# A change to a kernel

A Trainium2 kernel in raw Bass. Each change is traced through the code before it is run; then its result is given, and at the end why.

## The inputs

From the reference program:

~~~python
kernel_name = 'mk_xattn_seq_d1_seqx_r8_8bf6b4'
~~~

The reference program's inputs, by name, type and shape:

~~~text
x: float32 [8, 256, 256]
ctx_2048: float32 [8, 1601, 256]
mask_BxS2_bf1: bool [8, 1601]
L0_xattn_Wq: float32 [256, 256]
L0_xattn_Wk: float32 [256, 256]
L0_xattn_Wv: float32 [256, 256]
L0_xattn_Wo: float32 [256, 256]
L0_xattn_ln_gamma: float32 [256]
L0_xattn_ln_beta: float32 [256]
L0_xattn_gate: float32 [1]
~~~

## The kernel

This version passes the check below. Parts that the changes do not touch are left out, as marked.

~~~python
import struct
from contextlib import ExitStack
import numpy as np
import concourse.bass as bass
from concourse import mybir
ALU = mybir.AluOpType
ACT = mybir.ActivationFunctionType
AX = mybir.AxisListType
F32 = mybir.dt.float32
BF16 = mybir.dt.bfloat16
U8 = mybir.dt.uint8
F32R = mybir.dt.float32r
P = 128
B, T, S, D = 8, 256, 1601, 256
HEADS, HD = 16, 16
SCALE = HD ** -0.5
EPS = 1e-5
MASKED = -1e30
TC = T // P
DC = D // P
SC = -(-S // P)
SPAD = SC * P
SLAST = S - (SC - 1) * P
QUAD = 4
QUADS = HEADS // QUAD
STEPS = QUADS * SC
PARTS = 2
NEGS = 3
TILE = P // 2
PAIRS = HEADS // 2
NEG_ROW = 2 * HD
MASK_ROW = NEG_ROW + NEGS
LOW_ROW = MASK_ROW + 1
ALL_ROWS = LOW_ROW + HD
K_ROWS = ((0, 0), (HD, 0), (LOW_ROW, 1))
Q_ROWS = ((0, 0), (HD, 1), (LOW_ROW, 0))
PIECES = 4
S_EVEN = S + S % 2
CUTS = [min(2 * -(-S_EVEN * p // (2 * PIECES)), S) for p in range(PIECES + 1)]
FINDS = QUAD * TC * PIECES
LINKS = 5
PROBS = 4
WHOLE = 3
DMA = 16
AUDIO_DMAS = -(-SC // 4)
KHALF = 2
LEAD = 18
SEARCHES = sorted(
    ((SC * q - LEAD + n * SC // FINDS) % STEPS, q, n, (SC * q - LEAD + n * SC // FINDS < 0) * 1)
    for q in range(QUADS) for n in range(FINDS)
)
SEARCHES.sort(key=lambda f: (f[0], f[3], f[1], f[2]))
LAST_SEARCH = max(s for s, q, n, d in SEARCHES if q == QUADS - 1 and d == 0)
SIDES = {
    1: "XT0 XT1", 3: "O3- QT0", 5: "XT2 XT3", 7: "A0- XT4", 9: "XT5 QP0", 11: "QP1 M1", 13: "XT6 K0",
    15: "K1", 17: "O0 K2", 19: "K3", 21: "F0-", 23: "M2 F1-",
    25: "V0 V1", 27: "V2 V3", 29: "O1 V4", 31: "V5 V6", 33: "V7", 35: "V8", 37: "M3 V9",
    39: "K4", 41: "K5", 43: "O2 K6", 45: "K7", 47: "V10", 49: "M0 V11", 51: "V12",
}
def batch_ahead(name):
    if name.endswith("-"):
        return -1
    return 0 if name in ("O0", "O1", "O2", "M1", "M2", "M3") else 1
UNITS = [(step, name.strip("-").rstrip("0123456789"), int(name.strip("-").lstrip("XTKVQPOAFM")), batch_ahead(name))
         for step, names in sorted(SIDES.items()) for name in names.split()]
FIRST_STEP = {"QT": 0, "QP": 0, "V": 20}
def first_step(unit):
    return min(FIRST_STEP.get(unit[1], STEPS), unit[0])
FIRST_UNITS = sorted((at for at, u in enumerate(UNITS) if u[3] == 1), key=lambda at: first_step(UNITS[at]))
PER = {k: sum(u[1] == k for u in UNITS) for k in {u[1] for u in UNITS}}
HIGH_BY_ACT = 4
STATS_FROM = 20
EPS_STEP = STATS_FROM + SC + 1
REFINE_STEP = EPS_STEP + 2
MIXES = {}
for k in range(STEPS):
    straddles = k % 2 == 1 and k % SC == 0
    MIXES.setdefault((k - k % 2 + (4 if straddles else 2)) % STEPS, []).append(k)
MIXED_COPY = {2 * -(-SC * (q + 1) // 2) % STEPS: q for q in range(QUADS)}
SCORE_BANKS, FOUND_BANKS, SIDE_BANKS = 2, 3, 2
HALVES = 2 * STEPS
PE_ORDER = "fAfBf"
QUAD_DMAS = QUAD * len(K_ROWS) + 2
Q_DMAS = 2 * len(Q_ROWS)
def first_slot(at):
    return FIRST_UNITS.index(at) % (SIDE_BANKS + SCORE_BANKS)
def last_first_unit(slot, at=None):
    before = FIRST_UNITS if at is None else FIRST_UNITS[:FIRST_UNITS.index(at)]
    return [first for first in before if first_slot(first) == slot][-1:]
def last_use(entries, at, banks, b):
    for back in range(0, 2):
        for n in range(at - 1 if back == 0 else len(entries) - 1, -1, -1):
            if n % banks == at % banks and 0 <= b - back + entries[n][3] < B:
                return n, -back
    return None
def xattn_kernel(nc, x, ctx, mask, wq, wk, wv, wo, gamma, beta, gate, out):
    with ExitStack() as stack:
        def sb(name, shape, dt=F32):
            return stack.enter_context(nc.sbuf_tensor(name, shape, dt))
        def ps(name, shape, dt=F32):
            return stack.enter_context(nc.psum_tensor(name, shape, dt))
        def sem(name):
            return stack.enter_context(nc.semaphore(name))
        q_scratch = nc.dram_tensor("q_scratch", (PARTS, KHALF, P, T), F32, kind="Internal").ap()
        bias_scratch = nc.dram_tensor("bias_scratch", (B, SPAD), F32, kind="Internal").ap()
        scores = ps("scores", [P, SCORE_BANKS, 2 * T])
        found = ps("found", [P, FOUND_BANKS, 512])
# ... lines 108 to 111 left out
        v_rows = sb("v_rows", [P, 2, SC, HEADS, HD + 1])
        probs = sb("probs", [P, PROBS, QUAD * T])
        audio = sb("audio", [P, SC, D])
        audio_hi = sb("audio_hi", [P, DC, S_EVEN], F32R)
        audio_lo = sb("audio_lo", [P, DC, S_EVEN], F32R)
# ... lines 117 to 123 left out
        w_hi = sb("w_hi", [P, 2, DC, D], F32R)
        w_lo = sb("w_lo", [P, 2, DC, D], F32R)
# ... lines 126 to 135 left out
        mask_t = sb("mask_t", [P, SC, B])
# ... lines 137 to 154 left out
        taken = {k: sem(f"taken_{k}") for k in [*PER, "W", "MT"]}
        scores_full = sem("scores_full")
        probs_ready = sem("probs_ready")
# ... lines 158 to 201 left out
        gate_ready = sem("gate_ready")
        def wait(eng, semaphore, value):
            if value <= 0:
                return
            eng.wait_ge(semaphore, value)
        def exists(b):
            return 0 <= b < B
        def run_batches(eng, body):
            for b in range(-1, B + 1):
                body(b)
        def side_units(b, k):
            def step(u):
                return first_step(u) if b == -1 else u[0]
            units = [(u[1], u[2], b + u[3], at) for at, u in enumerate(UNITS) if step(u) == k and 0 <= b + u[3] < B]
            return sorted(units, key=lambda u: FIRST_UNITS.index(u[3])) if b == -1 else units
        def is_first(n, at):
            return n == 0 and UNITS[at][3] == 1
        def side_bank(at, n):
            if not is_first(n, at):
                return sides[:, at % SIDE_BANKS, :]
            slot = first_slot(at)
            return sides[:, slot, :] if slot < SIDE_BANKS else scores[:, slot - SIDE_BANKS, :]
        def searches(b, k):
            return [(b + d, q, n, at) for at, (s, q, n, d) in enumerate(SEARCHES)
                    if s == k and 0 <= b + d < B]
        def find_of(n):
            par, piece, c, pair = 1 - n % 2, n // 2 % PIECES, n // (2 * PIECES) % TC, n // (2 * PIECES * TC)
            return 2 * pair + par, c, piece
        def row_tiles(b, k):
            found_first = [find_of(n)[0] % 2 for _, _, n, _ in searches(b, k)][:1] or [1]
            return (1 - found_first[0], found_first[0])
        def audio_places(index):
            group, i = divmod(index, DC)
            whole = audio_t[:, index % WHOLE, :]
            if index < PER["XT"] - 1:
                return whole, (slice(0, P), i, slice(4 * P * group, 4 * P * (group + 1)))
            return (whole[:, 0:DC * SLAST].rearrange("p (i s) -> p i s", i=DC),
                    (slice(0, P), slice(0, DC), slice(P * (SC - 1), S)))
        def split_audio(engine, index):
            whole, where = audio_places(index)
            engine.tensor_tensor(audio_lo[where], whole, audio_hi[where].bitcast(F32),
                                 ALU.subtract).then_inc(audio_low, 1)
        def project(out, stationary, moving):
            products = [(i, a, b) for i in range(DC) for a, b in ((0, 0), (0, 1), (1, 0))]
            for at, (i, a, b) in enumerate(products):
                mm = nc.tensor.matmul(out, stationary(a, i), moving(b, i),
                                      start=(at == 0), stop=(at == len(products) - 1))
            return mm
        def weight_bank(n):
            return (found[:, 1, :], found[:, 2, :], scores[:, 0, :], scores[:, 1, :])[n]
        def normalise(engine, c):
            engine.tensor_scalar(audio[:, c, :], audio[:, c, :], mean_var[:, c, 0:1], rstd[:, c:c + 1],
                                 ALU.subtract, ALU.mult).then_inc(normed, 1)
        block = stack.enter_context(nc.Block())
        def load_audio(sp, b, groups=range(AUDIO_DMAS)):
            wait(sp, full["XT"], PER["XT"] * b)
            for g in groups:
                if g < AUDIO_DMAS - 1:
                    sp.dma_start(audio[:, 4 * g:4 * g + 4, :],
                                 ctx[b, 4 * P * g:4 * P * (g + 1), :].rearrange("(c p) d -> p c d", p=P))\
                      .then_inc(audio_in[g], DMA)
                else:
                    if b == 0:
                        sp.wait_ge(audio_pad, 1)
                    sp.dma_start(audio[0:SLAST, SC - 1, :], ctx[b, (SC - 1) * P:S, :])\
                      .then_inc(audio_in[g], DMA)
        def load_text(sp, b):
            wait(sp, full["QT"], b)
            sp.dma_start(text[:, :, :], x[b].rearrange("(c p) d -> p c d", p=P)).then_inc(text_in, DMA)
        @block.sync
        def _(sp):
            def load_weight(n):
                sp.dma_start(w_in[:, n], (wk, wv, wq, wo)[n].rearrange("(c p) d -> p c d", p=P))\
                  .then_inc(w_loaded[n], DMA)
# ... lines 276 to 284 left out
            def load_q(n):
                wait(sp, taken["QP"], PER["QP"] * (n + 1))
                wait(sp, q_in, DMA * Q_DMAS * n)
                sp.dma_start(q_scratch.rearrange("a h r t -> r a h t"),
                             q_parts[:, :, :].rearrange("r a (h t) -> r a h t", h=KHALF).bitcast(F32))\
                  .then_inc(q_stored, DMA)
                wait(sp, q_stored, DMA * (n + 1))
                wait(sp, scores_full, HALVES * (n - 1))
                if n == 0:
                    sp.wait_ge(pool_ready, 1)
# ... lines 295 to 300 left out
            def load_k(n, q):
                wait(sp, taken["K"], PER["K"] * n + PIECES * (q // 2 + 1))
                wait(sp, scores_full, HALVES * (n - 1) + 2 * SC * (q + 1))
                if n == 0:
                    sp.wait_ge(ones_ready, q + 1)
# ... lines 306 to 318 left out
            def body(b):
                if exists(b):
                    load_k(b, QUADS - 1)
                if exists(b + 2):
                    load_text(sp, b + 2)
                    load_audio(sp, b + 2)
                if exists(b + 1):
                    load_q(b + 1)
                    load_k(b + 1, 0)
                if exists(b - 1):
                    wait(sp, taken["F"], PER["F"] * b)
                    sp.dma_start(out[b - 1].rearrange("(c p) d -> p c d", p=P), result[:, :, :])\
                      .then_inc(stored, DMA)
                if exists(b):
                    wait(sp, taken["F"], PER["F"] * b)
                    sp.dma_start(residual[:, :, :], x[b].rearrange("(c p) d -> p c d", p=P))\
                      .then_inc(residual_in, DMA)
                if exists(b + 1):
                    for q in range(1, QUADS - 1):
                        load_k(b + 1, q)
# ... lines 339 to 341 left out
        def _(pe):
            pe.wait_ge(ident_ready, 1)
            def transpose_weight(n):
                pe.wait_ge(w_loaded[n], DMA)
                for i in range(DC):
                    for o in range(DC):
                        mm = nc.tensor.transpose(weight_bank(n)[:, D * i + P * o:D * i + P * (o + 1)],
                                                 w_in[:, n, o, P * i:P * (i + 1)], ident[:, :])
                mm.then_inc(full["W"], 1)
            transpose_weight(2)
            def later_setup():
                for n in (0, 1, 3):
                    transpose_weight(n)
                pe.wait_ge(mask_f_ready, 1)
                for c in range(SC):
                    mm = nc.tensor.transpose(found[:, 0, B * c:B * (c + 1)], mask_f[:, P * c:P * (c + 1)],
                                             ident[0:B, 0:B])
                mm.then_inc(full["MT"], 1)
                pe.wait_ge(ident_bf_ready, 1)
                pe.wait_ge(dve_ready, 1)
            def free_first(at):
                _, kind, index, _ = UNITS[at]
                pe.wait_ge(taken[kind], index + 1)
            def free_side(b, at):
                if b == -1:
                    slot = first_slot(at)
                    for last in last_first_unit(slot, at):
                        free_first(last)
                    if slot == SIDE_BANKS + 1:
                        pe.wait_ge(taken["W"], 4)
                    return
                last = last_use(UNITS, at, SIDE_BANKS, b)
                if b == 0 and (last is None or last[1] < 0):
                    for first in last_first_unit(at % SIDE_BANKS):
                        free_first(first)
                elif last is not None:
                    _, kind, index, d = UNITS[last[0]]
                    pe.wait_ge(taken[kind], PER[kind] * (b + last[1] + d) + index + 1)
            def unit(kind, index, n, at):
                side = side_bank(at, n)
                if kind == "V":
                    c, rows = index, P if index < SC - 1 else SLAST
                    mm = project(side[0:rows, 0:D],
                                 lambda part, i: (audio_hi, audio_lo)[part][:, i, P * c:P * c + rows],
                                 lambda part, i: (w_hi, w_lo)[part][:, 1, i, :])
                elif kind == "K":
                    half, piece = divmod(index, PIECES)
                    lo, hi = CUTS[piece], CUTS[piece + 1] + CUTS[piece + 1] % 2
                    if half == 0:
                        pe.wait_ge(audio_low, PER["XT"] * n + min(DC * -(-hi // (4 * P)), PER["XT"]))
                    if index == 0 and n == 0:
                        pe.wait_ge(w_low, 2)
                        pe.wait_ge(even_pad, 2)
                    mm = project(side[:, 0:hi - lo],
                                 lambda part, i: (w_hi, w_lo)[part][:, 0, i, P * half:P * (half + 1)],
                                 lambda part, i: (audio_hi, audio_lo)[part][:, i, lo:hi])
                elif kind == "XT":
                    if index < PER["XT"] - 1:
                        group, i = divmod(index, DC)
                        pe.wait_ge(normed, SC * n + 4 * group + 4)
                        for c in range(4):
                            mm = nc.tensor.transpose(side[:, P * c:P * (c + 1)],
                                                     audio[:, 4 * group + c, P * i:P * (i + 1)], ident[:, :])
                    else:
                        pe.wait_ge(normed, SC * (n + 1))
                        for i in range(DC):
                            mm = nc.tensor.transpose(side[:, P * i:P * i + SLAST],
                                                     audio[0:SLAST, SC - 1, P * i:P * (i + 1)],
                                                     ident[0:SLAST, 0:SLAST])
# ... lines 411 to 423 left out
                elif kind == "M":
                    pe.wait_ge(max_parts, QUADS * n + index + 1)
                    for m in range(2 * TC):
                        for par in range(2):
# ... lines 428 to 431 left out
                elif kind == "O":
                    pe.wait_ge(mixed_taken, QUADS * n + index + 1)
                    for c in range(TC):
                        mm = nc.tensor.transpose(side[:, P * c:P * (c + 1)],
                                                 mixed_sb[:, P * c:P * (c + 1)], ident[:, :])
                elif kind == "A":
                    pe.wait_ge(taken["O"], QUADS * (n + 1))
                    for i in range(DC):
                        for c in range(TC):
                            m = TC * i + c
                            mm = nc.tensor.transpose(side[:, P * m:P * (m + 1)],
                                                     attn[:, c, P * i:P * (i + 1)], ident[:, :])
                else:
                    pe.wait_ge(taken["A"], n + 1)
                    for i in range(DC):
                        mm = nc.tensor.matmul(side[:, 0:D], attn_t[:, TC * i + index, :],
                                              w_t[:, 1, i, :], start=(i == 0), stop=(i == DC - 1))
                mm.then_inc(full[kind], 1)
            def score(b, k, half):
                q, c = divmod(k, SC)
                at = 2 * k + half
                last = [n for n in range(at - HALVES, at) if n % HALVES % SCORE_BANKS == at % SCORE_BANKS][-1]
                wait(pe, probs_ready, HALVES * b + last + 1)
                if b == 0 and at < SCORE_BANKS:
                    for first in last_first_unit(SIDE_BANKS + at):
                        free_first(first)
                if c == 0 and half == 0:
                    pe.wait_ge(taken["M"], QUADS * b + q + 1)
                first = TILE * row_tiles(b, k)[half]
                for j in range(2):
                    mm = nc.tensor.matmul(scores[:, at % SCORE_BANKS, T * j:T * (j + 1)],
                                          k_rows[first:first + ALL_ROWS, 2 * q + j, P * c:P * (c + 1)],
                                          q_rows[first:first + ALL_ROWS, b % 2, 2 * q + j, :],
                                          start=True, stop=True)
                mm.then_inc(scores_full, 1)
            def find(b, body_b, q, n, at):
                if body_b == -1 and n == 0:
                    pe.wait_ge(taken["MT"], 1)
                if n == 0:
                    pe.wait_ge(quad_in[q], DMA * QUAD_DMAS * (b + 1))
                    pe.wait_ge(q_in, DMA * Q_DMAS * (b + 1))
                    pe.wait_ge(q_cleared, 2 * (b + 1))
                last = last_use(SEARCHES, at, FOUND_BANKS, body_b)
                if last is not None:
                    _, lq, ln, d = SEARCHES[last[0]]
                    pe.wait_ge(found_taken, FINDS * (QUADS * (body_b + last[1] + d) + lq) + ln + 1)
                j, c, piece = find_of(n)
                first, pair = TILE * (j % 2), 2 * q + j // 2
                lo, hi = CUTS[piece], CUTS[piece + 1] + CUTS[piece + 1] % 2
                nc.tensor.matmul(found[:, at % FOUND_BANKS, 0:hi - lo],
                                 q_rows[first:first + ALL_ROWS, b % 2, pair, P * c:P * (c + 1)],
                                 k_rows[first:first + ALL_ROWS, pair, lo:hi], start=True, stop=True)\
                    .then_inc(found_full, 1)
            def mix(b, k):
                q, c = divmod(k, SC)
                pe.wait_ge(probs_ready, HALVES * b + 2 * k + 2)
                if c == 0:
                    wait(pe, mixed_taken, QUADS * b + q)
                if q == 0:
                    pe.wait_ge(taken["V"], SC * b + c + 1)
                if q == 0 and c == 0:
                    pe.wait_ge(v_mask, b + 1)
                tiles = row_tiles(b, k)
                for j in range(QUAD):
                    at = 2 * tiles.index(j % 2) + j // 2
                    mm = nc.tensor.matmul(mixed[32 * j:32 * j + HD + 1, 0:T], v_rows[:, b % 2, c, QUAD * q + j, :],
                                          probs[:, k % PROBS, T * at:T * (at + 1)],
                                          start=(c == 0), stop=(c == SC - 1))
                mm.then_inc(mixed_done, 1)
            def body(b):
                for k in range(STEPS):
                    finds = iter(searches(b, k))
                    for what in PE_ORDER + "f" * FINDS:
                        if what in "AB" and exists(b):
                            score(b, k, "AB".index(what))
                        if what == "f":
                            search = next(finds, None)
                            if search is not None:
                                batch, q, n, at = search
                                find(batch, b, q, n, at)
                    for step in MIXES.get(k, ()):
                        of = b - (k == 0)
                        if exists(of):
                            mix(of, step)
                    for kind, index, n, at in side_units(b, k):
                        free_side(b, at)
                        unit(kind, index, n, at)
                        if b == -1 and kind == "QP" and index == PER["QP"] - 1:
                            later_setup()
            run_batches(pe, body)
        @block.scalar
        def _(act):
            act.dma_start(gamma_c[:, :], gamma.rearrange("(c p) -> p c", p=P),
                          allow_slow_non_contiguous=True).then_inc(consts_in, DMA)
            act.dma_start(beta_c[:, :], beta.rearrange("(c p) -> p c", p=P),
                          allow_slow_non_contiguous=True).then_inc(consts_in, DMA)
            act.dma_start(gate_c[:, :], gate.partition_broadcast(P)).then_inc(consts_in, DMA)
            act.wait_ge(consts_in, 3 * DMA)
            nc.scalar.activation(tanh_gate[:, :], gate_c[:, :], ACT.Tanh).then_inc(gate_ready, 1)
            def take_weight(n, count):
                act.wait_ge(full["W"], count)
                to = w_hi[:, n] if n < 2 else w_t[:, n - 2]
                nc.scalar.activation(to.rearrange("p i o -> p (i o)"), weight_bank(n), ACT.Copy)\
                    .then_inc(taken["W"], 1)
            take_weight(2, 1)
            def later_setup():
                for count, n in enumerate((0, 1, 3)):
                    take_weight(n, count + 2)
                act.wait_ge(mask_in, DMA)
                act.wait_ge(mask_pad, 1)
                nc.scalar.activation(mask_f[:, 0:S], mask_u8[:, :], ACT.Copy).then_inc(mask_f_ready, 1)
                act.wait_ge(mask_f_ready, 1)
                nc.scalar.activation(bias, mask_f[:, :], ACT.Copy, bias=MASKED, scale=-MASKED)\
                    .then_inc(bias_ready, 1)
                act.wait_ge(full["MT"], 1)
                nc.scalar.activation(mask_t[:, :, :].rearrange("p c b -> p (c b)"), found[:, 0, 0:SC * B],
                                     ACT.Copy).then_inc(taken["MT"], 1)
                act.wait_ge(dve_ready, 1)
            def take(kind, index, n, at):
                side = side_bank(at, n)
                if kind == "XT":
                    act.wait_ge(full["XT"], PER["XT"] * n + index + 1)
                    wait(act, audio_low, PER["XT"] * n + max(index + 1 - WHOLE, 0))
                    last_unit = index == PER["XT"] - 1
                    if not last_unit:
                        group, i = divmod(index, DC)
                        spans = [(i, 4 * P * group, 4 * P, 0)]
                    else:
                        spans = [(i, P * (SC - 1), SLAST, P * i) for i in range(DC)]
                    for i, to, width, frm in spans:
                        whole = audio_t[:, index % WHOLE, SLAST * i * last_unit:SLAST * i * last_unit + width]
                        for tile in (whole, audio_hi[:, i, to:to + width])[:2 if n == 0 and index < HIGH_BY_ACT else 1]:
                            last = nc.scalar.activation(tile, side[:, frm:frm + width], ACT.Identity,
                                                        bias=beta_c[:, i:i + 1], scale=gamma_c[:, i:i + 1])
                    last.then_inc(taken["XT"], 1)
                elif kind == "QT":
                    act.wait_ge(full["QT"], n + 1)
                    nc.scalar.activation(text_t[:, :, :].rearrange("p i t -> p (i t)"), side[:, 0:DC * T],
                                         ACT.Copy).then_inc(taken["QT"], 1)
                elif kind == "QP":
                    act.wait_ge(full["QP"], PER["QP"] * n + index + 1)
                    wait(act, q_stored, DMA * n)
                    nc.scalar.activation(q_parts[:, 0, T * index:T * (index + 1)], side[:, 0:T], ACT.Copy, scale=SCALE)\
                        .then_inc(q_high, 1)
                elif kind == "K":
                    half, piece = divmod(index, PIECES)
                    act.wait_ge(full["K"], PER["K"] * n + index + 1)
                    if piece == 0:
                        for q in (2 * (1 - half), 2 * (1 - half) + 1):
                            wait(act, quad_in[q], DMA * QUAD_DMAS * (n + half))
                    lo, hi = CUTS[piece], CUTS[piece + 1]
                    nc.scalar.activation(k_parts[:, 0, lo:hi], side[:, 0:hi - lo], ACT.Copy)\
                        .then_inc(k_high, 1)
                elif kind == "V":
                    act.wait_ge(full["V"], PER["V"] * n + index + 1)
                    if index == 0 and n == 0:
                        act.wait_ge(taken["MT"], 1)
                    if index == 0 and n == 1:
                        act.wait_ge(bias_stored, DMA)
                    if index == 0:
                        wait(act, mixed_done, STEPS * (n - 1))
                    rows = P if index < SC - 1 else SLAST
                    nc.scalar.activation(v_rows[0:rows, n % 2, index, :, 0:HD],
                                         side[0:rows, 0:D].rearrange("p (h d) -> p h d", d=HD),
                                         ACT.Copy, scale=mask_t[0:rows, index, n:n + 1]).then_inc(taken["V"], 1)
                elif kind == "M":
                    act.wait_ge(full["M"], PER["M"] * n + index + 1)
                    for par in range(2):
                        rows = slice(TILE * par + NEG_ROW, TILE * par + NEG_ROW + NEGS)
                        last = nc.scalar.activation(
                            q_rows[rows, n % 2, 2 * index:2 * index + 2, :].rearrange("p h t -> p (h t)"),
                            side[rows, :], ACT.Copy)
                    last.then_inc(taken["M"], 1)
                elif kind == "A":
                    act.wait_ge(full["A"], n + 1)
                    nc.scalar.activation(attn_t[:, :, :].rearrange("p m t -> p (m t)"), side[:, :], ACT.Copy)\
                        .then_inc(taken["A"], 1)
            def body(b):
                for k in range(STEPS):
                    if exists(b):
                        wait(act, mixed_done, STEPS * b + k - PROBS + 1)
                        for half in range(2):
                            at = 2 * k + half
                            act.wait_ge(scores_full, HALVES * b + at + 1)
                            nc.scalar.activation(probs[:, k % PROBS, 2 * T * half:2 * T * (half + 1)],
                                                 scores[:, at % SCORE_BANKS, :], ACT.Exp)\
                                .then_inc(probs_ready, 1)
                    for unit in side_units(b, k):
                        take(*unit)
                        if b == -1 and unit[0] == "QP" and unit[1] == PER["QP"] - 1:
                            later_setup()
            run_batches(act, body)
        @block.vector
        def _(dve):
            nc.vector.memset(mask_f[:, S:SPAD], 0.0).then_inc(mask_pad, 1)
            nc.vector.memset(audio[64:P, SC - 1, :], 0.0).then_inc(audio_pad, 1)
            nc.vector.memset(audio_hi[:, :, S:S_EVEN].bitcast(F32), 0.0).then_inc(even_pad, 1)
            nc.vector.memset(audio_lo[:, :, S:S_EVEN].bitcast(F32), 0.0).then_inc(even_pad, 1)
            nc.vector.memset(mean_var[:, :, :], 1.0)
            nc.vector.memset(minus_half[:, :], -0.5)
            for buf in range(2):
                nc.vector.memset(v_rows[64:P, buf, SC - 1], 0.0)
            nc.vector.memset(mixed[:, :], 0.0).then_inc(dve_ready, 1)
            dve.wait_ge(dve_ready, 1)
            dve.wait_ge(ident_ready, 1)
            nc.vector.tensor_copy(ident_bf[:, :], ident[:, :]).then_inc(ident_bf_ready, 1)
            def search(b, q, n, at):
                quad = QUADS * b + q
                j, c, piece = find_of(n)
                width = CUTS[piece + 1] - CUTS[piece]
                dve.wait_ge(found_full, FINDS * quad + n + 1)
                nc.vector.tensor_reduce(piece_max[:, q % 2, TC * j + c, piece:piece + 1], found[:, at % FOUND_BANKS, 0:width],
                                        AX.X, ALU.max).then_inc(found_taken, 1)
            def split_max(b, q, link):
# ... lines 646 to 651 left out
                if link == 1:
                    wait(dve, full["M"], quad)
                dve.wait_ge(max_chain, (LINKS - 1) * quad + link)
                if link == 1:
# ... lines 656 to 664 left out
            def split_weights():
                for n in range(2):
                    dve.wait_ge(taken["W"], n + 2)
                    nc.vector.tensor_tensor(w_lo[:, n].rearrange("p i o -> p (i o)"), weight_bank(n),
                                            w_hi[:, n].rearrange("p i o -> p (i o)").bitcast(F32),
                                            ALU.subtract).then_inc(w_low, 1)
            def take(kind, index, n, at):
                side = side_bank(at, n)
                if kind == "K":
                    dve.wait_ge(k_high, PER["K"] * n + index + 1)
                    half, piece = divmod(index, PIECES)
                    lo, hi = CUTS[piece], CUTS[piece + 1]
                    nc.vector.tensor_tensor(k_parts[:, 1, lo:hi], side[:, 0:hi - lo],
                                            k_parts[:, 0, lo:hi].bitcast(F32), ALU.subtract)\
                        .then_inc(taken["K"], 1)
                elif kind == "QP":
                    dve.wait_ge(q_high, PER["QP"] * n + index + 1)
                    part = slice(T * index, T * (index + 1))
                    nc.vector.scalar_tensor_tensor(q_parts[:, 1, part], side[:, 0:T], SCALE, q_parts[:, 0, part].bitcast(F32),
                                                   ALU.mult, ALU.subtract).then_inc(taken["QP"], 1)
                elif kind == "O":
                    quad = QUADS * n + index
                    dve.wait_ge(full["O"], quad + 1)
                    sums = side[:, 0:TC * P].rearrange("p (c j e) -> p c j e", c=TC, j=QUAD)
                    nc.vector.reciprocal(inv_sum[:, :, :], sums[:, :, :, HD]).then_inc(inverted, 1)
                    dve.wait_ge(inverted, quad + 1)
                    width = QUAD * HD
                    nc.vector.tensor_tensor(
                        attn[:, :, width * index:width * (index + 1)].rearrange("p c (j d) -> p c j d", j=QUAD),
                        sums[:, :, :, 0:HD],
                        inv_sum[:, :, :].unsqueeze(3).broadcast_to([P, TC, QUAD, HD]),
                        ALU.mult).then_inc(taken["O"], 1)
                elif kind == "XT" and n == 0:
                    dve.wait_ge(taken["XT"], index + 1)
                    if index >= HIGH_BY_ACT:
                        whole, where = audio_places(index)
                        nc.vector.tensor_copy(audio_hi[where], whole).then_inc(first_high, 1)
                        dve.wait_ge(first_high, index - HIGH_BY_ACT + 1)
                    split_audio(nc.vector, index)
                elif kind == "F":
                    dve.wait_ge(full["F"], PER["F"] * n + index + 1)
                    dve.wait_ge(residual_in, DMA * (n + 1))
                    if n == 0:
                        dve.wait_ge(gate_ready, 1)
                    wait(dve, stored, DMA * n)
                    nc.vector.scalar_tensor_tensor(
                        result[:, index, :], side[:, 0:D], tanh_gate[:, 0:1], residual[:, index, :], ALU.mult, ALU.add)\
                        .then_inc(taken["F"], 1)
            def statistics(n, c):
                if c % 4 == 0:
                    dve.wait_ge(audio_in[c // 4], DMA * (n + 1))
                rows = P if c < SC - 1 else SLAST
                nc.vector.bn_stats(bn[0:rows, c, :], audio[0:rows, c, :]).then_inc(stats, 1)
            def aggregate(n, c):
                rows = P if c < SC - 1 else SLAST
                dve.wait_ge(stats, SC * n + c + 1)
                nc.vector.bn_aggr(mean_var[0:rows, c, :], bn[0:rows, c, :]).then_inc(moments, 1)
            def add_eps(n):
                dve.wait_ge(moments, SC * (n + 1))
                nc.vector.tensor_scalar(var_eps[:, :], mean_var[:, :, 1], EPS, None, ALU.add)\
                    .then_inc(eps_added, 1)
# ... lines 726 to 751 left out
            def normalisation(n, k):
# ... lines 753 to 755 left out
                if k == STATS_FROM:
                    wait(dve, normed, SC * n)
                if STATS_FROM <= k < STATS_FROM + SC:
                    pieces.append(lambda: statistics(n, k - STATS_FROM))
# ... lines 760 to 763 left out
                if k in (REFINE_STEP, REFINE_STEP + 1):
                    pieces += [lambda i=i: refine(n, 2 * (k - REFINE_STEP) + i) for i in range(2)]
                return pieces
            first_normalisation()
            def body(b):
                for k in range(STEPS):
                    pieces = normalisation(b + 2, k)
                    for nb, nq, n, at in searches(b, k):
                        search(nb, nq, n, at)
                        if n == FINDS - 1:
                            split_max(nb, nq, 0)
                        elif n < LINKS - 1 and (nb > 0 or nq > 0):
                            split_max(nb - (nq == 0), (nq - 1) % QUADS, n + 1)
                        if pieces:
                            pieces.pop(0)()
                    if b == B - 1 and k == LAST_SEARCH:
                        for link in range(1, LINKS):
                            split_max(b, QUADS - 1, link)
                    for unit in side_units(b, k):
                        take(*unit)
                    if k in MIXED_COPY:
                        of, q = b - (k == 0), MIXED_COPY[k]
                        if exists(of):
                            quad = QUADS * of + q
                            dve.wait_ge(mixed_done, STEPS * of + SC * (q + 1))
                            wait(dve, full["O"], quad)
                            nc.vector.tensor_copy(mixed_sb[:, :], mixed[:, 0:T])\
                                .then_inc(mixed_taken, 1)
                    for piece in pieces:
                        piece()
            run_batches(dve, body)
        @block.gpsimd
        def _(pool):
            nc.gpsimd.memset(ident[:, :], 0.0).then_inc(ident0, 1)
            pool.wait_ge(ident0, 1)
            nc.gpsimd.affine_select(out=ident[:, :], in_=ident[:, :], compare_op=ALU.not_equal, fill=1.0,
                                    base=0, pattern=[[-1, P]], channel_multiplier=1).then_inc(ident_ready, 1)
            pool.wait_ge(ident_ready, 1)
            nc.gpsimd.memset(q_rows[:, :, :, :].rearrange("p a h t -> p (a h t)").bitcast(F32), 1.0)\
                .then_inc(pool_ready, 1)
            pool.wait_ge(pool_ready, 1)
            def clear_negs(n):
                for par in range(2):
                    rows = slice(TILE * par + NEG_ROW, TILE * par + NEG_ROW + NEGS)
                    nc.gpsimd.memset(q_rows[rows, n % 2].rearrange("p h t -> p (h t)").bitcast(F32), 0.0)\
                        .then_inc(q_cleared, 1)
                    pool.wait_ge(q_cleared, 2 * n + par + 1)
            def ones_of_k(q):
                nc.gpsimd.memset(k_rows[:, 2 * q:2 * q + 2, :].rearrange("p h s -> p (h s)").bitcast(F32), 1.0)\
                    .then_inc(ones_ready, 1)
                pool.wait_ge(ones_ready, q + 1)
            clear_negs(0)
            ones_of_k(0)
            def power(n):
                pool.wait_ge(eps_added, n + 1)
                nc.gpsimd.tensor_tensor(rstd0[:, :], var_eps[:, :], minus_half[:, :], ALU.pow)\
                    .then_inc(powered, 1)
            def mask_columns(n):
                if n == 1:
                    pool.wait_ge(bias_stored, DMA)
                wait(pool, mixed_done, STEPS * (n - 1))
                nc.gpsimd.tensor_copy(v_rows[:, n % 2, :, :, HD],
                                      mask_t[:, :, n:n + 1].broadcast_to([P, SC, HEADS])).then_inc(v_mask, 1)
            def body(b):
                n = b + 1
                if exists(n) and n > 0:
                    wait(pool, scores_full, HALVES * (n - 1))
                    pool.wait_ge(normed, SC * (n + 1))
                    clear_negs(n)
                    for u in range(PER["XT"]):
                        pool.wait_ge(taken["XT"], PER["XT"] * n + u + 1)
                        whole, where = audio_places(u)
                        nc.gpsimd.tensor_copy(audio_hi[where], whole).then_inc(audio_high, 1)
                        pool.wait_ge(audio_high, PER["XT"] * (n - 1) + u + 1)
                        split_audio(nc.gpsimd, u)
                if n == 0:
                    pool.wait_ge(normed, SC)
                    for q in range(1, QUADS):
                        ones_of_k(q)
                    pool.wait_ge(taken["MT"], 1)
                if exists(n):
                    mask_columns(n)
                if exists(b + 2):
                    power(b + 2)
                    pool.wait_ge(rstd_ready, b + 3)
                    for c in range(SC):
                        normalise(nc.gpsimd, c)
            power(0)
            run_batches(pool, body)
_INS = ["x", "ctx_2048", "mask_BxS2_bf1", "L0_xattn_Wq", "L0_xattn_Wk", "L0_xattn_Wv", "L0_xattn_Wo",
        "L0_xattn_ln_gamma", "L0_xattn_ln_beta", "L0_xattn_gate"]
def kernel(**inputs):
# ... lines 856 to 859 left out
    for name in _INS:
        a = np.ascontiguousarray(inputs[name])
        arrays[f"in_{name}"] = a
        args.append(nc.dram_tensor(f"in_{name}", a.shape, mybir.dt.from_np(a.dtype), kind="ExternalInput").ap())
    out = nc.dram_tensor("out_dram", (B, T, D), F32, kind="ExternalOutput").ap()
# ... lines 865 to 868 left out
~~~

## The check

Each version is built for the chip and then run in the instruction-level simulator with its race detector on. The run must end, and the outputs must be finite and agree with the reference within bounds. A version can fail by a data race, a semaphore race, a deadlock, NaN or inf, wrong values, a read of memory that it has not written, or a refusal by the build. The simulator fills memory that was never written with NaN and refuses most reads of bytes that still belong to an earlier tile. The race detector takes semaphore waits and drains, with what follows from them, as order. Queue order serves between TensorE's matmuls and transposes, except in the row-tile case below; on another engine it does not order a compute instruction's write after an earlier compute instruction's read, whatever the distance. It also counts as data races, when nothing orders them, two engines on one PSUM bank and 32-partition quadrant, reads included; two matmuls from different row tiles of one tiling mode into one bank and quadrant; and two Pool instructions in which different Q7 cores both read or both write the same 16 partitions, the cores being counted from each operand's start partition. A wait on an engine's compute instruction covers its earlier compute instructions. Most reads of SBUF or PSUM bytes last written under another tensor's name are refused, padding included.

## Change 1, to the kernel above

~~~diff
--- before.py
+++ after.py
@@ -52,10 +52,10 @@
 SEARCHES.sort(key=lambda f: (f[0], f[3], f[1], f[2]))
 LAST_SEARCH = max(s for s, q, n, d in SEARCHES if q == QUADS - 1 and d == 0)
 SIDES = {
-    1: "XT0 XT1", 3: "O3- QT0", 5: "XT2 XT3", 7: "A0- XT4", 9: "XT5 QP0", 11: "QP1 M1", 13: "XT6 K0",
+    1: "XT0 XT1", 3: "O3- QT0", 5: "XT2 XT3", 7: "A0- XT4", 9: "XT5 QP0", 11: "M1 QP1", 13: "XT6 K0",
     15: "K1", 17: "O0 K2", 19: "K3", 21: "F0-", 23: "M2 F1-",
-    25: "V0 V1", 27: "V2 V3", 29: "O1 V4", 31: "V5 V6", 33: "V7", 35: "V8", 37: "M3 V9",
-    39: "K4", 41: "K5", 43: "O2 K6", 45: "K7", 47: "V10", 49: "M0 V11", 51: "V12",
+    25: "V0", 27: "V1", 29: "O1", 31: "V2", 33: "V3", 35: "V4", 37: "M3",
+    39: "K4", 41: "K5", 43: "O2 K6", 45: "K7", 47: "V5", 49: "M0", 51: "V6",
 }
 def batch_ahead(name):
     if name.endswith("-"):
@@ -76,10 +76,10 @@
 for k in range(STEPS):
     straddles = k % 2 == 1 and k % SC == 0
     MIXES.setdefault((k - k % 2 + (4 if straddles else 2)) % STEPS, []).append(k)
-MIXED_COPY = {2 * -(-SC * (q + 1) // 2) % STEPS: q for q in range(QUADS)}
-SCORE_BANKS, FOUND_BANKS, SIDE_BANKS = 2, 3, 2
+MIXED_COPY = {2 * -(-SC * (q + 1) // 2) % STEPS + 1: q for q in range(QUADS)}
+SCORE_BANKS, FOUND_BANKS, SIDE_BANKS = 3, 3, 1
 HALVES = 2 * STEPS
-PE_ORDER = "fAfBf"
+PE_ORDER = "fAfBfCfDf"
 QUAD_DMAS = QUAD * len(K_ROWS) + 2
 Q_DMAS = 2 * len(Q_ROWS)
 def first_slot(at):
@@ -230,6 +230,8 @@
         def row_tiles(b, k):
             found_first = [find_of(n)[0] % 2 for _, _, n, _ in searches(b, k)][:1] or [1]
             return (1 - found_first[0], found_first[0])
+        def v_chunks(index):
+            return [c for c in (2 * index, 2 * index + 1) if c < SC]
         def audio_places(index):
             group, i = divmod(index, DC)
             whole = audio_t[:, index % WHOLE, :]
@@ -248,7 +250,7 @@
                                       start=(at == 0), stop=(at == len(products) - 1))
             return mm
         def weight_bank(n):
-            return (found[:, 1, :], found[:, 2, :], scores[:, 0, :], scores[:, 1, :])[n]
+            return (found[:, 1, :], found[:, 2, :], scores[:, 0, :], scores[:, 2, :])[n]
         def normalise(engine, c):
             engine.tensor_scalar(audio[:, c, :], audio[:, c, :], mean_var[:, c, 0:1], rstd[:, c:c + 1],
                                  ALU.subtract, ALU.mult).then_inc(normed, 1)
@@ -367,7 +369,7 @@
                     slot = first_slot(at)
                     for last in last_first_unit(slot, at):
                         free_first(last)
-                    if slot == SIDE_BANKS + 1:
+                    if slot == SIDE_BANKS + 2:
                         pe.wait_ge(taken["W"], 4)
                     return
                 last = last_use(UNITS, at, SIDE_BANKS, b)
@@ -380,10 +382,11 @@
             def unit(kind, index, n, at):
                 side = side_bank(at, n)
                 if kind == "V":
-                    c, rows = index, P if index < SC - 1 else SLAST
-                    mm = project(side[0:rows, 0:D],
-                                 lambda part, i: (audio_hi, audio_lo)[part][:, i, P * c:P * c + rows],
-                                 lambda part, i: (w_hi, w_lo)[part][:, 1, i, :])
+                    for c in v_chunks(index):
+                        rows = P if c < SC - 1 else SLAST
+                        mm = project(side[0:rows, D * (c % 2):D * (c % 2 + 1)],
+                                     lambda part, i: (audio_hi, audio_lo)[part][:, i, P * c:P * c + rows],
+                                     lambda part, i: (w_hi, w_lo)[part][:, 1, i, :])
                 elif kind == "K":
                     half, piece = divmod(index, PIECES)
                     lo, hi = CUTS[piece], CUTS[piece + 1] + CUTS[piece + 1] % 2
@@ -450,16 +453,16 @@
             def score(b, k, half):
                 q, c = divmod(k, SC)
                 at = 2 * k + half
-                last = [n for n in range(at - HALVES, at) if n % HALVES % SCORE_BANKS == at % SCORE_BANKS][-1]
-                wait(pe, probs_ready, HALVES * b + last + 1)
-                if b == 0 and at < SCORE_BANKS:
-                    for first in last_first_unit(SIDE_BANKS + at):
+                nth = HALVES * b + at
+                wait(pe, probs_ready, nth - SCORE_BANKS + 1)
+                if nth < SCORE_BANKS:
+                    for first in last_first_unit(SIDE_BANKS + nth):
                         free_first(first)
                 if c == 0 and half == 0:
                     pe.wait_ge(taken["M"], QUADS * b + q + 1)
                 first = TILE * row_tiles(b, k)[half]
                 for j in range(2):
-                    mm = nc.tensor.matmul(scores[:, at % SCORE_BANKS, T * j:T * (j + 1)],
+                    mm = nc.tensor.matmul(scores[:, nth % SCORE_BANKS, T * j:T * (j + 1)],
                                           k_rows[first:first + ALL_ROWS, 2 * q + j, P * c:P * (c + 1)],
                                           q_rows[first:first + ALL_ROWS, b % 2, 2 * q + j, :],
                                           start=True, stop=True)
@@ -488,7 +491,7 @@
                 if c == 0:
                     wait(pe, mixed_taken, QUADS * b + q)
                 if q == 0:
-                    pe.wait_ge(taken["V"], SC * b + c + 1)
+                    pe.wait_ge(taken["V"], PER["V"] * b + c // 2 + 1)
                 if q == 0 and c == 0:
                     pe.wait_ge(v_mask, b + 1)
                 tiles = row_tiles(b, k)
@@ -499,25 +502,30 @@
                                           start=(c == 0), stop=(c == SC - 1))
                 mm.then_inc(mixed_done, 1)
             def body(b):
-                for k in range(STEPS):
-                    finds = iter(searches(b, k))
+                for k in range(0, STEPS, 2):
+                    finds = iter(searches(b, k) + searches(b, k + 1))
                     for what in PE_ORDER + "f" * FINDS:
-                        if what in "AB" and exists(b):
-                            score(b, k, "AB".index(what))
+                        if what in "ABCD" and exists(b):
+                            score(b, k + "ABCD".index(what) // 2, "ABCD".index(what) % 2)
                         if what == "f":
                             search = next(finds, None)
                             if search is not None:
                                 batch, q, n, at = search
                                 find(batch, b, q, n, at)
-                    for step in MIXES.get(k, ()):
-                        of = b - (k == 0)
-                        if exists(of):
-                            mix(of, step)
-                    for kind, index, n, at in side_units(b, k):
-                        free_side(b, at)
-                        unit(kind, index, n, at)
-                        if b == -1 and kind == "QP" and index == PER["QP"] - 1:
-                            later_setup()
+                    units = side_units(b, k) + side_units(b, k + 1)
+                    early = units[:-1] if exists(b) else []
+                    for part in (early, None, units[len(early):]):
+                        if part is None:
+                            for step in MIXES.get(k, ()):
+                                of = b - (k == 0)
+                                if exists(of):
+                                    mix(of, step)
+                            continue
+                        for kind, index, n, at in part:
+                            free_side(b, at)
+                            unit(kind, index, n, at)
+                            if b == -1 and kind == "QP" and index == PER["QP"] - 1:
+                                later_setup()
             run_batches(pe, body)
         @block.scalar
         def _(act):
@@ -590,10 +598,13 @@
                         act.wait_ge(bias_stored, DMA)
                     if index == 0:
                         wait(act, mixed_done, STEPS * (n - 1))
-                    rows = P if index < SC - 1 else SLAST
-                    nc.scalar.activation(v_rows[0:rows, n % 2, index, :, 0:HD],
-                                         side[0:rows, 0:D].rearrange("p (h d) -> p h d", d=HD),
-                                         ACT.Copy, scale=mask_t[0:rows, index, n:n + 1]).then_inc(taken["V"], 1)
+                    for c in v_chunks(index):
+                        rows = P if c < SC - 1 else SLAST
+                        last = nc.scalar.activation(
+                            v_rows[0:rows, n % 2, c, :, 0:HD],
+                            side[0:rows, D * (c % 2):D * (c % 2 + 1)].rearrange("p (h d) -> p h d", d=HD),
+                            ACT.Copy, scale=mask_t[0:rows, c, n:n + 1])
+                    last.then_inc(taken["V"], 1)
                 elif kind == "M":
                     act.wait_ge(full["M"], PER["M"] * n + index + 1)
                     for par in range(2):
@@ -614,7 +625,7 @@
                             at = 2 * k + half
                             act.wait_ge(scores_full, HALVES * b + at + 1)
                             nc.scalar.activation(probs[:, k % PROBS, 2 * T * half:2 * T * (half + 1)],
-                                                 scores[:, at % SCORE_BANKS, :], ACT.Exp)\
+                                                 scores[:, (HALVES * b + at) % SCORE_BANKS, :], ACT.Exp)\
                                 .then_inc(probs_ready, 1)
                     for unit in side_units(b, k):
                         take(*unit)
@@ -782,7 +793,7 @@
                     for unit in side_units(b, k):
                         take(*unit)
                     if k in MIXED_COPY:
-                        of, q = b - (k == 0), MIXED_COPY[k]
+                        of, q = b - (k == 1), MIXED_COPY[k]
                         if exists(of):
                             quad = QUADS * of + q
                             dve.wait_ge(mixed_done, STEPS * of + SC * (q + 1))
~~~

### Trace

1. Hunks in order.
   - SIDES: M1 now precedes QP1; V0..V12 become V0..V6 (PER["V"]=7).
   - MIXED_COPY moves one step later. SCORE_BANKS goes 2 to 3 and SIDE_BANKS 2 to 1; PE_ORDER covers two steps.
   - `v_chunks` is new. `weight_bank(3)` becomes scores bank 2, and `free_side` tests `SIDE_BANKS + 2`.
   - Unit V projects two chunks into columns 0:256 and 256:512 of a side.
   - `score` uses `nth` for its bank and its wait; `mix` waits on `taken["V"]` by c//2.
   - The TensorE body runs in pairs, with `early` units before the mixes.
   - ScalarE V take does two chunks; the Exp reads bank nth%3.
   - VectorE uses `of = b - (k == 1)`.

2. Constants: SC=13, STEPS=52, HALVES=104, FINDS=32, SLAST=65. Scores, found and sides held 2+3+2=7 banks and now hold 3+3+1=7, if `sides` (declaration left out) follows SIDE_BANKS, as `sides[:, at % SIDE_BANKS, :]` suggests. No SBUF growth.

3. Startup slots. FIRST_UNITS is QT0, QP0, QP1, XT0..6, K0..3, V0..6, K4..7, M0, modulo 4 slots. Slot 0 is the side; slots 1, 2, 3 are scores 0, 1, 2. QP0 now lands in scores 0, where `transpose_weight(2)` wrote. Can it overwrite before ScalarE reads? The QP branch is left out, but its operands are w_t (written by `take_weight(2, 1)`) and text_t (QT's take, later on ScalarE); a wait for either covers the weight copy. QP1 uses scores 1, untouched by weights.

4. Weight 3 goes to scores 2. Its first later user is XT0, slot 3 = SIDE_BANKS+2, where `pe.wait_ge(taken["W"], 4)` stands. Weights are taken in order 2, 0, 1, 3, so 4 is right. Setup ends in PE order after QP1 and ScalarE follows the same order.

5. Handover to scores. Slot ends: slot 0 K7 (index 24), slot 1 M0 (25), slot 2 K5 (22), slot 3 K6 (23). Score nth=0,1,2 waits M0, K5, K6 through `last_first_unit(SIDE_BANKS + nth)`. nth=3 waits probs_ready 1. At b=0 XT0, `last_use` gives V6 with back -1, so `free_first` waits K7 taken (8). No slot is left unguarded.

6. Score bank. The writer uses nth%3 and ScalarE reads `(HALVES * b + at) % SCORE_BANKS`, the same number; 104%3=2, so the running count matters and both carry it. Wait nth-2 means Exp of nth-3 is done: at b=1, at=0, nth=104, wait 102, bank 2, whose last use is 101. Correct.

7. V. V0 covers chunks 0,1; V6 covers chunk 12 only, 65 rows, columns 0:256. The second chunk's start flag clears bank bits of a group already finished; the Trainium skill says only bits, not data, are cleared, so chunk 0 survives. ScalarE reads both halves after full["V"], and taken["V"] rides on the last copy, covering the earlier one. Mix c=12 waits 7b+7; c=0 waits 7b+1. Does V still follow audio_low? V0 follows K3, whose half-0 pieces waited for it. V6 at 51 precedes XT0 of the next body on the PE queue, and Pool rewrites audio_hi only after that XT is taken.

8. Mix and copy steps. MIXES keys are all even: 2:[0,1], 14:[12], 16:[13,14,15], 26:[24,25], 40:[38], 42:[39,40,41], 0:[50,51]. MIXED_COPY is {15:0, 27:1, 41:2, 1:3}. Mix 12 is at 14, copy at 15, mix 13 at 16 waits mixed_taken. Quad 3 mixes end at key 0 of the next body, copy at 1 with `of = b-1`, mix 0 at 2. O3 at 3, O0 at 17, O1 at 29, O2 at 43 all follow their copies.

9. Does one side bank with paired steps deadlock? ScalarE at step k waits mixed_done 52b+k-3.
   - Pair 16: mixes so far 13. Step 16 needs 13, met. Step 17 needs 14, given only by mix 13 in this pair. Score D (at=35) needs probs_ready 33, i.e. step 16's first half only.
   - Early is [O0]; it needs K1 taken at step 15 and the copy at 15. Mixes follow, then K2, which needs O0 taken on VectorE.
   - Pair 42 is alike: 39 done, step 42 needs 39, early [O2], K6 after the mixes.
   - Pair 0: XT0 early waits V6 of step 51; ScalarE step 1 needs 52b-2, and key 50 has delivered 50 of the previous batch. XT1 comes after the mixes.
   In bodies 0 to 7 a pair has at most two units, so at most one is early and its side bank waits only for a unit of an earlier pair.

10. Finds against VectorE. The pair's finds for k and k+1 are all issued before mixes and units. VectorE searches at k and k+1 precede its takes and copy at k+1; no copy stands at an even step now, so found_taken cannot wait for mixes later in the same pair. M1: quad 1 searches end at 7, links at 8, 8, 8, 9, M1 in pair 10. Its free wait is QP0, taken at step 9. PE, ScalarE and UNITS agree on M1 then QP1. Scores of quad 1 start in pair 12, after M1.

11. Loads for finds moved a step earlier: quad 1 at 47 is issued in pair 46, K half 0 ended at 19 and scores 0..25 are done; quad 3 at 21 in pair 20 waits for loads tied to the previous batch. Quad 0 at 34 needs K3 (19) and QP1 (11). None needs a unit of the same pair.

12. Collisions. Each unit's write waits for its predecessor's take, so ScalarE/VectorE reads of the only side bank are ordered; K's take is VectorE after k_high, covering ScalarE's read. Different row tiles into one scores or found bank are separated by probs_ready or found_taken. At b=B, units go after mixes; O3 finds O2 of b=7 by `last_use`. Nothing opens there.

13. Unseen parts of `first_normalisation`, `split_max` and the QP branch are not judged. The riskiest access is the early unit before the straddling mixes of pairs 16 and 42; `early = units[:-1]` leaves K2 and K6 after the mixes. Banks, counts and orders all match on the printed lines. The forecast is a pass.

Verdict before the run: it passes the check (chance of passing: 85 in 100).

### Result

The version passed the check. It also gave the right result on a Trainium2 chip.

## Why change 1 passed

A near version deadlocked:

~~~text
DeadlockException: Deadlock detected!
simulate(): machine quiescent with 24 timeline(s) still parked — deadlock:
  core 0 I-12672: parked on SemWait { wait: SyncWait { sync_type: semaphore, id: 120, ant_name: Some("taken_W"), wait_mode: sem_ge_imm, wait_value: Some(2), wait_reg: None }, receive_overhead_ns: 7 }
  core 0 I-15960: parked on SemWait { wait: SyncWait { sync_type: semaphore, id: 142, ant_name: Some("normed"), wait_mode: sem_ge_imm, wait_value: Some(13), wait_reg: None }, receive_overhead_ns: 35 }
[cut]
~~~

From that version to this one:

~~~diff
--- before.py
+++ after.py
@@ -251,5 +251,5 @@
             return mm
         def weight_bank(n):
-            return (found[:, 1, :], found[:, 2, :], scores[:, 0, :], scores[:, 1, :])[n]
+            return (found[:, 1, :], found[:, 2, :], scores[:, 0, :], scores[:, 2, :])[n]
         def normalise(engine, c):
             engine.tensor_scalar(audio[:, c, :], audio[:, c, :], mean_var[:, c, 0:1], rstd[:, c:c + 1],
@@ -370,5 +370,5 @@
                     for last in last_first_unit(slot, at):
                         free_first(last)
-                    if slot == SIDE_BANKS + 1:
+                    if slot == SIDE_BANKS + 2:
                         pe.wait_ge(taken["W"], 4)
                     return
~~~

The tightest place is the startup loan of score banks to weight transposes. `FIRST_UNITS` begins QT0, QP0, QP1, XT0, and with one side bank plus three score banks these take slots 0, 1, 2, 3. Slot 2 is scores bank 1 and slot 3 is scores bank 2.

TensorE runs `later_setup()` only after QP1, and that call issues the transposes of weights 0, 1 and 3. Until then `taken["W"]` can reach only 1, from `take_weight(2, 1)`.

The near version kept weight 3 in `scores[:, 1, :]` and the test `slot == SIDE_BANKS + 1`, which is now slot 2. QP1 therefore waited for `taken["W"]` to reach 4 before the transposes that would raise it: TensorE blocked on its own later work. In its message a wait on `taken_W` for 2 is parked, which fits `dve.wait_ge(taken["W"], n + 2)` at n=0. The park on `normed` at 13 is likely Pool's `pool.wait_ge(normed, SC)`, downstream. TensorE's own entry is not among the printed lines.

Here weight 3 sits in `scores[:, 2, :]` and the wait stands at `SIDE_BANKS + 2`, slot 3. Its first user is XT0, after `later_setup()`, so 4 is reachable. In the kernel before the change `SIDE_BANKS + 1` was also slot 3. The rule comes from the code: a queue cannot wait for its own later instructions.

The trace in hindsight. The forecast was right. Step 4 decided it: weight 3 in scores 2, XT0 at slot 3, the wait for 4 after setup. It did not spell out that a wait at slot 2 would have stopped QP1, and step 13 ranked the early unit as riskier; that other order was not run.

Recounted: slot ends K7, M0, K5, K6; score nth=104 on bank 2 with wait 102; mixes 13, 14, 15 under key 16; copies at 15, 27, 41 and 1; quad 1 searches ending at 7.

Step 2 guessed at the `sides` declaration, step 3 leaned on the left-out QP branch, and step 11 on partly left-out loads. The simulator pass settles these for the simulator; the separate chip run gave the right result.

To carry over. When a change to bank counts renumbers the slots shared by setup data and first units, find which unit now meets each guard, and check that everything on that same queue that the guard's count depends on is issued earlier.
